# A change to a kernel

A Trainium2 kernel in raw Bass. Each change is traced through the code before it is run; then its result is given, and at the end why.

## The inputs

The reference program's inputs, by name, type and shape:

~~~text
x: float32 [16, 64, 512]
ctx_1024: float32 [16, 1601, 512]
mask_1x1xSxS2_ik0: int32 [1, 1, 64, 1601]
L0_xattn_w_q: float32 [512, 512]
L0_xattn_w_k: float32 [512, 512]
L0_xattn_w_v: float32 [512, 512]
L0_xattn_w_o: float32 [512, 512]
L0_attn_w_qkv: float32 [512, 1536]
L0_attn_b_qkv: float32 [1536]
L0_attn_a_q: float32 [32, 16]
L0_attn_b_q: float32 [16, 32]
L0_attn_a_v: float32 [32, 16]
L0_attn_b_v: float32 [16, 32]
L0_attn_w_proj: float32 [512, 512]
L0_attn_b_proj: float32 [512]
L0_ffn_wg1: float32 [512, 128]
L0_ffn_bg1: float32 [128]
L0_ffn_wg2: float32 [128, 40]
L0_ffn_bg2: float32 [40]
L0_ffn_We: float32 [20, 512, 512]
L0_ffn_be: float32 [20, 512]
~~~

## The kernel

This version passes the check below. Parts that the changes do not touch are left out, as marked.

~~~python
import concourse.bass as bass
from concourse import mybir
from contextlib import ExitStack
class Tally:
    def __init__(self, sem):
        self.sem, self.n = sem, 0
    def on(self, ins):
        self.n += 1
        ins.then_inc(self.sem, 1)
        return ins
def perceiver(nc, t, out):
    f32, f32r, i32, u32 = mybir.dt.float32, mybir.dt.float32r, mybir.dt.int32, mybir.dt.uint32
    ALU, ACT, AX = mybir.AluOpType, mybir.ActivationFunctionType, mybir.AxisListType
    NB, D, T, CW, PW, NC_, E, X8 = 16, 512, 1024, 400, 112, 5, 20, 15
    EPS = 1e-5
    SCALE = 32.0 ** -0.5
    R, X, EARLY, SPLIT, BLOCKS = 8, 11, 4, 9, 35
    LAST, LEAD = E + X8, 96
    root = ExitStack()
    with root:
        def sem(name):
            return root.enter_context(nc.semaphore(name))
        def sb(name, shape, dt=f32, es=root):
            return es.enter_context(nc.sbuf_tensor(name, shape, dt))
        banks = root.enter_context(nc.psum_tensor("bank", [128, 8, 512], f32))
# ... lines 26 to 106 left out
        be = sb("be", [128, D])
# ... lines 108 to 155 left out
        names = """d_cst d_x0 d_x1 d_ctx d_cap d_xn d_raw0 d_raw1 d_par
            v_own p_ids v_ids g_rstd v_mv v_var v_xn p_xt a_xt v_xt a_w v_w p_q a_q g_own g_zero
            a_ctx v_ctx p_k a_k v_k p_v a_v p_s v_max a_exp v_pt d_sh p_pv v_o v_cap v_cor a_cor v_rl g_pn v_dg p_dg  v_lora s_bar
            a_h v_h g_h p_o v_x1 s_redo v_r g_r g_ln a_nx p_n a_n v_n2 p_wl a_wl v_wl p_bl v_bl p_qd a_qd v_qd
# ... lines 160 to 163 left out
        S = {n: sem(n) for n in names}
# ... lines 165 to 170 left out
        BARRIER = 5
        REDONE = BARRIER + 16
        def mm3(pe, o, lhs, rhs, start, stop):
            pe.matmul(o, lhs[0], rhs[0], start=start, stop=False)
            pe.matmul(o, lhs[0], rhs[1], start=False, stop=False)
            return pe.matmul(o, lhs[1], rhs[0], start=False, stop=stop)
        def turn4(pe, bank, of, n=128):
            for k in range(4):
                last = pe.transpose(bank[0:n, k * 128:(k + 1) * 128], of(k), ident)
            return last
        def kview(bank):
            return bank[:, :].rearrange("p (k n) -> p k n", k=4)
        def made(n):
            return 25 * (n // 8) + (0, 4, 7, 10, 13, 16, 19, 22)[n % 8]
        def shared(n):
            return CW * (n % 8 + 1) % 128
        def tile_columns(v, k, j):
            m, at_key = divmod(128 * j, CW)
            c = LEAD + CW * (m % 2) + at_key if m % 2 == 0 or at_key + 128 <= CW else LEAD + at_key - CW
            return v[:, k, c:c + 128]
        def columns(n):
            return slice(LEAD + CW * (n % 2), LEAD + CW * (n % 2) + CW)
        def frame(p8):
            return pp[:, D * p8 + PW:D * p8 + D]
        def weight_columns(n, p8, i4):
            c = D * p8 + PW - CW * (n % 8) % 128 + 128 * i4
            return pp[:, c:c + 128]
# ... lines 198 to 203 left out
        def read_by(what, i):
            if what == "k":
                return S["v_k" if i % 2 else "a_k"], i // 2 + 1
            return S[{"q": "a_q", "v": "a_v", "e": "v_x1"}[what]], i + 1
        def at(what, i):
            return pb[use_of[what, i] % 3]
        def freed(what, i):
            n = use_of[what, i]
            return [read_by(*uses[n - 3])] if n >= 3 else []
        def early(v, i):
            return v[:, :, i % 2 * 128:(i % 2 + 1) * 128]
        def tensor(pe):
            pe.wait_ge(S["d_cst"], 16)
            pe.wait_ge(S["v_ids"], 1)
            pe.transpose(pb[7][0:NC_, 0:128], fl[:, 0:NC_], ident).then_inc(S["p_ids"], 1)
            def turn_x(i):
                pe.wait_ge(S["v_xn"], i + 1)
                if i >= 2:
                    pe.wait_ge(S["v_xt"], i - 1)
                turn4(pe, pb[5 + i % 2], lambda k: xn[:, i % 2, k * 128:(k + 1) * 128]).then_inc(S["p_xt"], 1)
            def queries(hf):
                pe.wait_ge(S["v_w"], 1)
                pe.wait_ge(S["v_xt"], 4 * hf + 4)
                for m in range(4):
                    for ready in freed("q", 4 * hf + m):
                        pe.wait_ge(*ready)
                    for k in range(4):
                        last = mm3(pe, at("q", 4 * hf + m)[:, :], [w[:, k, m * 128:(m + 1) * 128] for w in wh[0]],
                                   [v[:, k, :] for v in xt], k == 0, k == 3)
                    last.then_inc(S["p_q"], 1)
            def k_part(n, g):
                c = columns(n)
                pe.wait_ge(S["v_w"], 2)
                pe.wait_ge(S["v_ctx"], n + 1)
                for ready in freed("k", 4 * n + g):
                    pe.wait_ge(*ready)
                for k in range(4):
                    last = mm3(pe, at("k", 4 * n + g)[:, 0:CW], [w[:, k, g * 128:(g + 1) * 128] for w in wk],
                               [chi[:, k, c], clo[:, k, c]], k == 0, k == 3)
                last.then_inc(S["p_k"], 1)
            def v_part(n, j):
                pe.wait_ge(S["v_w"], 3)
                if j % 25 % 3 == 0 and j % 25 not in (0, 24):
                    pe.wait_ge(S["v_ctx"], n + 2)
                for ready in freed("v", j):
                    pe.wait_ge(*ready)
                for k in range(4):
                    last = mm3(pe, at("v", j)[:, :], [tile_columns(c, k, j % 25) for c in (chi, clo)],
                               [w[:, k, :] for w in wv], k == 0, k == 3)
                last.then_inc(S["p_v"], 1)
            def s_part(n, half):
                b = n % 16
                pe.wait_ge(S["a_k"], 2 * n + half + 1)
                pe.wait_ge(S["v_k"], 2 * n + half + 1)
                pe.wait_ge(S["a_q"], 4 * (b // 8) + 4)
                if 2 * n + half:
                    pe.wait_ge(S["v_max"], 8 * n + 4 * half)
                else:
                    pe.wait_ge(S["v_lora"], 2)
                    pe.wait_ge(S["v_xt"], 8)
                for c in range(2):
                    for j in range(4):
                        r = slice(32 * j, 32 * j + 32)
                        last = pe.matmul(scores[64 * c:64 * c + 64, j, :], qc[r, 2 * half + c, 64 * b:64 * b + 64],
                                         kk[r, 2 * half + c, :], start=True, stop=True)
                        if c:
                            last.then_inc(S["p_s"], 1)
            def pv_part(n, half):
                if half == 0:
                    pe.wait_ge(S["d_sh"], 256 * (n + 1))
                    pe.wait_ge(S["a_v"], made(n + 1))
                    if n:
                        pe.wait_ge(S["v_o"], n)
                for c in range(2):
                    for i4 in range(4):
                        for j in range(4):
                            g = 2 * half + c
                            last = pe.matmul(turned[32 * j:32 * j + 32, g, :].rearrange("p (a q) -> p a q", a=2),
                                             vv[:, (25 * (n // 8) + 3 * (n % 8) + i4) % 4, 128 * g + 32 * j:128 * g + 32 * j + 32],
                                             pt[:, 2 * c:2 * c + 2, i4, 128 * half + 32 * j:128 * half + 32 * j + 32],
                                             start=(i4 == 0), stop=(i4 == 3))
                last.then_inc(S["p_pv"], 1)
            def spread(n):
                pe.wait_ge(S["v_o"], n)
                for p8 in range(8):
                    half, j = divmod(p8, 4)
                    pe.wait_ge(S["v_dg"], 8 * (n - 16) + p8 + 1)
                    for c in range(2):
                        last = pe.matmul(spreads[32 * j:32 * j + 32, 2 * half + c, :], one32[:, :],
                                         zero[:, 64 * c:64 * c + 64], start=True, stop=True)
                    last.then_inc(S["p_dg"], 1)
            def out_product(i):
                for k in range(4):
                    last = mm3(pe, at("e", i)[:, :], [early(v, i)[:, k, :] for v in oh],
                               [v[:, k, :] for v in wh[0]], k == 0, k == 3)
                return last
            def early_out(i):
                pe.wait_ge(S["v_h"], i + 1)
                for ready in freed("e", i):
                    pe.wait_ge(*ready)
                out_product(i).then_inc(S["p_o"], 1)
            def redo():
                pe.drain().then_inc(S["s_redo"], 1)
                for i in range(EARLY):
                    pe.wait_ge(S["s_redo"], REDONE + 4 * i + 2)
                    out_product(i).then_inc(S["s_redo"], 1)
                pe.wait_ge(S["s_redo"], REDONE + 4 * EARLY)
            def cross(seg):
                for n in range(16 * seg, 16 * seg + NB):
                    old = n > 16 * seg
                    values = list(range(made(n), made(n + 1)))
                    if n:
                        for g in range(3):
                            k_part(n, g)
                    s_part(n, 0)
                    if n:
                        k_part(n, 3)
                    v_part(n, values[0])
                    s_part(n, 1)
                    v_part(n, values[1])
                    if old:
                        pv_part(n - 1, 0)
                        pv_part(n - 1, 1)
                    if old and seg:
                        spread(n - 1)
                    for j in values[2:]:
                        v_part(n, j)
                last = 16 * seg + NB - 1
                if not seg:
                    for i in range(EARLY):
                        early_out(i)
                for half in range(2):
                    pv_part(last, half)
                if seg:
                    spread(last)
            turn_x(0)
            turn_x(1)
            pe.wait_ge(S["v_ids"], 2)
            pe.matmul(pb[7][0:1, 0:10], fr[:, :], cst[0:NC_, 128:138], start=True, stop=True).then_inc(S["p_ids"], 1)
            turn_x(2)
            turn_x(3)
            pe.wait_ge(S["d_par"], 16)
            pe.wait_ge(S["v_ids"], 3)
            for j in range(2):
                last = pe.matmul(pb[7][:, j * 128:(j + 1) * 128], lora[:, 2 * j, :], lora[:, 2 * j + 1, :], start=True,
                                 stop=True)
            last.then_inc(S["p_ids"], 1)
            queries(0)
            turn_x(4)
            turn_x(5)
            k_part(0, 0)
            k_part(0, 1)
            turn_x(6)
            turn_x(7)
            k_part(0, 2)
            k_part(0, 3)
            queries(1)
            pe.wait_ge(S["v_ids"], 5)
            count = pe.value_load(ids[0:1, 5:6], min_val=1, max_val=5)
            cross(0)
            guards = []
            for seg in range(1, NC_):
                guards.append(pe.If(count > seg))
                guards[-1].__enter__()
                cross(seg)
            while guards:
                if len(guards) == 1:
                    redo()
                guards.pop().__exit__(None, None, None)
            pe.drain().then_inc(S["s_bar"], 1)
            def weight_lora(j, k):
                for g in range(4):
                    last = pe.matmul(pb[bank_of("wl", 4 * j + k)][:, g * 128:(g + 1) * 128],
                                     (raw[:, 1] if j else w2q_in)[:, g, k * 128:(k + 1) * 128], mbd[:, j, :], start=True,
                                     stop=True)
                last.then_inc(S["p_wl"], 1)
            def feature_major(m, hf, w, bank):
                for k in range(4):
                    last = mm3(pe, bank[:, :], [v[:, k, m * 128:(m + 1) * 128] for v in w],
                               [v[:, k, hf * 512:(hf + 1) * 512] for v in xu], k == 0, k == 3)
                return last
            def project(i, w, bank):
                for k in range(4):
                    last = mm3(pe, bank[:, :], [v[:, k, i * 128:(i + 1) * 128] for v in xu],
                               [v[:, k, :] for v in w], k == 0, k == 3)
                return last
            def out_tile(i):
                if i % 2:
                    pe.wait_ge(S["g_h"], i // 2 - 1)
                else:
                    pe.wait_ge(S["v_h"], EARLY + i // 2 - 1)
                pe.wait_ge(*before("o", i))
                project(i, wh[0], pb[bank_of("o", i)]).then_inc(S["p_o"], 1)
            def turn_norm(i):
                pe.wait_ge(S["a_nx"], i + 1)
                if i >= 2:
                    pe.wait_ge(S["v_n2"], i - 1)
                elif i == 1:
                    pe.wait_ge(S["v_wl"], 1)
                turn4(pe, pb[3 + i % 2], lambda k: xall[:, i, k * 128:(k + 1) * 128]).then_inc(S["p_n"], 1)
            def queries2(hf, m):
                pe.wait_ge(S["v_n2"], 4 * hf + 4)
                pe.wait_ge(S["v_wl"], 4)
                pe.wait_ge(*before("qd", 4 * hf + m))
                feature_major(m, hf, wh[1], pb[bank_of("qd", 4 * hf + m)]).then_inc(S["p_qd"], 1)
            def keys2(hf, m):
                pe.wait_ge(S["v_w2"], 1)
                pe.wait_ge(*before("kT", 4 * hf + m))
                feature_major(m, hf, wh[2], pb[bank_of("kT", 4 * hf + m)]).then_inc(S["p_kT"], 1)
            def values2(i):
                pe.wait_ge(S["v_wl"], 8)
                pe.wait_ge(*before("v2", i))
                project(i, wh[3], pb[bank_of("v2", i)]).then_inc(S["p_v2"], 1)
            pe.wait_ge(S["v_o"], NB)
            pe.wait_ge(d_raw[1], 32)
            for k in range(4):
                weight_lora(0, k)
            pe.wait_ge(S["s_bar"], BARRIER)
            out_tile(4)
            out_tile(5)
            turn_norm(0)
            turn_norm(1)
            pe.wait_ge(S["d_par"], 32)
            pe.wait_ge(S["v_wl"], 4)
            for c in range(8):
                last = pe.matmul(pb[6][:, c:c + 1], mbd[:, c // 4, :], bcol[:, c + c // 4 * 4:c + c // 4 * 4 + 1],
                                 start=True, stop=True)
            last.then_inc(S["p_bl"], 1)
            out_tile(6)
            turn_norm(2)
            turn_norm(3)
            out_tile(7)
            for m in range(4):
                queries2(0, m)
                if m < 2:
                    turn_norm(4 + 2 * m)
# ... lines 440 to 518 left out
            def gate_part(i, c):
                for k in range(4):
                    last = mm3(pe, pb[bank_of("g1", i)][:, c], [w[:, k, :] for w in g1],
                               [v[:, k, i * 512 + c.start:i * 512 + c.stop] for v in xu], k == 0, k == 3)
                return last
# ... lines 524 to 558 left out
            def biases(which):
                for i in which:
                    if i >= 3:
                        pe.wait_ge(S["v_y"], i - 2)
                    r = slice(32 * (i % 4), 32 * (i % 4) + E)
                    pe.matmul(pb[i % 3][:, :], gT[r, i // 4, :], be[r, :], start=True, stop=True).then_inc(S["p_be"], 1)
# ... lines 565 to 607 left out
        STEPS = len(beside)
# ... lines 609 to 619 left out
        def bank_of(what, i):
            return bank[what, i]
        def read(what, i):
            if what == "qd":
                return (S["a_qd"], i - 1) if i >= 4 else (S["v_qd" if i % 2 else "a_qd"], i // 2 + 1)
            name, base = done[what]
            return S[name], base + i + 1
        def before(what, i):
            n = place.index(((what, i), bank[what, i]))
            for use, b in reversed(place[:n]):
                if b == bank[what, i]:
                    return read(*use)
            return S["s_bar"], BARRIER
        def last_of(b):
            return read(*[use for use, at in place if at == b][-1])
        def we_split(eng, n):
            eng.wait_ge(S["a_we"], n + 1)
            if n:
                eng.wait_ge(S["v_we"], n)
            else:
                eng.wait_ge(S["g_we"], 1)
        def scalar(act):
            def copy(dst, src):
                return act.activation(dst, src, ACT.Copy)
            def weight_hi(dst, src, arrived):
                act.wait_ge(*arrived)
                copy(dst[0][:, :, :], src).then_inc(S["a_w"], 1)
            def out_weight_hi():
                act.wait_ge(S["p_q"], 8)
                act.wait_ge(d_raw[0], 48)
                copy(wh[0][0][:, :, :], wo_in[:, :, :]).then_inc(S["a_w"], 1)
            def turn_x(i):
                act.wait_ge(S["p_xt"], i + 1)
                if i >= 4:
                    act.wait_ge(S["p_q"], 4)
                copy(xt[0][:, :, (i % 4) * 128:(i % 4 + 1) * 128], kview(pb[5 + i % 2])).then_inc(S["a_xt"], 1)
            def context(n):
                act.wait_ge(S["d_ctx"], 16 * (n + 1))
                if n >= 2:
                    act.wait_ge(S["p_v"], made(n - 1))
                if n % 2 and shared(n):
                    copy(chi[:, :, LEAD - shared(n):LEAD], craw[:, :, CW - shared(n):CW])
                copy(chi[:, :, columns(n)], craw[:, :, :]).then_inc(S["a_ctx"], 1)
            def k_part(n, g):
                act.wait_ge(S["p_k"], 4 * n + g + 1)
                if n:
                    act.wait_ge(S["p_s"], 8 * (n - 1) + 4 * (g // 2) + 4)
                copy(kk[:, g, :], at("k", 4 * n + g)[:, 0:CW]).then_inc(S["a_k"], 1)
            def queries(hf):
                for m in range(4):
                    act.wait_ge(S["p_q"], 4 * hf + m + 1)
                    copy(qc[:, m, hf * 512:(hf + 1) * 512], at("q", 4 * hf + m)[:, :]).then_inc(S["a_q"], 1)
            def early_hi(i):
                dst = early(oh[0], i).rearrange("p c (b q) -> p c b q", b=2)
                return copy(dst, acct[:, 2 * i:2 * i + 2, :].rearrange("p b (c q) -> p c b q", c=4))
            def redo():
                act.drain().then_inc(S["s_redo"], 1)
                for i in range(EARLY):
                    act.wait_ge(S["s_redo"], REDONE + 4 * i)
                    early_hi(i).then_inc(S["s_redo"], 1)
# ... lines 680 to 698 left out
            def cross(seg):
                for n in range(16 * seg, 16 * seg + NB):
                    values = list(range(made(n), made(n + 1)))
                    if seg and n == 16 * seg:
                        context(n)
# ... lines 704 to 712 left out
                    exps(n, seg, 3)
                    value(n, values[0])
                    value(n, values[1])
                    for j in values[2:]:
                        value(n, j)
                    if n == 1:
                        out_weight_hi()
                    if not seg and 0 <= n - SPLIT < 2:
                        act.wait_ge(S["v_w"], 4)
                        act.wait_ge(S["v_o"], 2 * (n - SPLIT) + 2)
                        early_hi(n - SPLIT).then_inc(S["a_h"], 1)
# ... lines 724 to 756 left out
            def weight_lora(j, k):
                act.wait_ge(S["p_wl"], 4 * j + k + 1)
                copy(wh[1 + 2 * j][0][:, k, :], pb[bank_of("wl", 4 * j + k)][:, :]).then_inc(S["a_wl"], 1)
            def queries2(hf, m):
                act.wait_ge(S["p_qd"], 4 * hf + m + 1)
                act.wait_ge(S["v_bl"], 1)
                act.activation(q2[:, m, hf * 512:(hf + 1) * 512], pb[bank_of("qd", 4 * hf + m)][:, :], ACT.Identity,
                               bias=bl[:, m:m + 1]).then_inc(S["a_qd"], 1)
            def keys2(hf, m):
                act.wait_ge(S["p_kT"], 4 * hf + m + 1)
                act.activation(kT[:, m, hf * 512:(hf + 1) * 512], pb[bank_of("kT", 4 * hf + m)][:, :], ACT.Identity,
                               bias=bcol[:, 4 + m:5 + m]).then_inc(S["a_kT"], 1)
            def first_hi(i):
                dst = xu[0][:, :, i * 128:(i + 1) * 128].rearrange("p c (b q) -> p c b q", b=2)
                copy(dst, acct[:, 2 * i:2 * i + 2, :].rearrange("p b (c q) -> p c b q", c=4)).then_inc(S["a_h"], 1)
# ... lines 772 to 779 left out
            def norm_hi(i):
                act.wait_ge(S["p_n"], i + 1)
                copy(xu[0][:, :, i * 128:(i + 1) * 128], kview(pb[3 + i % 2])).then_inc(S["a_n"], 1)
# ... lines 783 to 813 left out
            def values2(i):
                act.wait_ge(S["p_v2"], i + 1)
                copy(v2[:, i, :], pb[bank_of("v2", i)][:, :]).then_inc(S["a_v2"], 1)
# ... lines 817 to 827 left out
            def gelu(hf):
                act.wait_ge(S["d_g1"], 32)
                act.wait_ge(S["p_g1"], hf + 1)
                act.wait_ge(S["p_sc"], 8)
                act.activation(hx[:, hf * 512:(hf + 1) * 512], pb[bank_of("g1", hf)][:, :], ACT.Gelu,
                               bias=gw[:, 20:21]).then_inc(S["a_gelu"], 1)
# ... lines 834 to 844 left out
            def norms(step):
                for i in range(8):
                    if norm_at[i] == step:
                        norm(8 + i, i, xall[:, i, :])
# ... lines 849 to 930 left out
        def vector(dve):
            own = Tally(S["v_own"])
            def rest(dst, src, hi):
                return dve.tensor_tensor(dst, src, hi.bitcast(f32), ALU.subtract)
            def weight_lo(dst, src, n):
                dve.wait_ge(S["a_w"], n)
                rest(dst[1][:, :, :], src, dst[0][:, :, :]).then_inc(S["v_w"], 1)
            def out_weight_lo():
                dve.wait_ge(S["a_w"], 4)
                rest(wh[0][1][:, :, :], wo_in[:, :, :], wh[0][0][:, :, :]).then_inc(S["v_w"], 1)
            def bn(i):
                own.on(dve.bn_stats(stats[:, i, :], x_sb[:, i, :]))
                dve.wait_ge(own.sem, own.n)
                return dve.bn_aggr(mv[:, i, :], stats[:, i, :])
            def variance(i, n):
                dve.wait_ge(own.sem, own.n)
                dve.tensor_scalar(rstd[:, i:i + n], mv[:, i:i + n, 1], EPS, None, ALU.add).then_inc(S["v_var"], 1)
            def norm(i, dst):
                return dve.tensor_scalar(dst, x_sb[:, i, :], mv[:, i, 0:1], rstd[:, i:i + 1], ALU.subtract, ALU.mult)
# ... lines 950 to 959 left out
            def scaled(i, n):
                dve.wait_ge(S["g_rstd"], i // 4 + 1)
                own.on(dve.tensor_scalar(rstd[:, i:i + n], rstd[:, i:i + n], rows[:, 1:2], None, ALU.mult))
                dve.wait_ge(own.sem, own.n)
            def apply_x(i):
                if i >= 2:
                    dve.wait_ge(S["p_xt"], i - 1)
                norm(i, xn[:, i % 2, :]).then_inc(S["v_xn"], 1)
            def turn_x(i):
                dve.wait_ge(S["a_xt"], i + 1)
                pv, c = kview(pb[5 + i % 2]), slice((i % 4) * 128, (i % 4 + 1) * 128)
                rest(xt[1][:, :, c], pv, xt[0][:, :, c]).then_inc(S["v_xt"], 1)
            def context(n):
                dve.wait_ge(S["a_ctx"], n + 1)
                c = columns(n)
                if n % 2 and shared(n):
                    ahead = slice(LEAD - shared(n), LEAD)
                    rest(clo[:, :, ahead], craw[:, :, CW - shared(n):CW], chi[:, :, ahead])
                rest(clo[:, :, c], craw[:, :, :], chi[:, :, c]).then_inc(S["v_ctx"], 1)
            def make_cap(seg):
                dve.wait_ge(S["d_cap"], 32 + 48 * (seg + 1))
                own.on(dve.tensor_scalar(cap[:, :], mski[:, :], 0.0, 1e9, ALU.not_equal, ALU.mult))
                dve.wait_ge(own.sem, own.n)
                dve.scalar_tensor_tensor(out=cap[:, :], in0=cap[:, :], scalar=-1e9, in1=excl[:, :], op0=ALU.add,
                                         op1=ALU.add).then_inc(S["v_cap"], 1)
            def k_part(n, g):
                dve.wait_ge(S["p_k"], 4 * n + g + 1)
                if n:
                    dve.wait_ge(S["p_s"], 8 * (n - 1) + 4 * (g // 2) + 4)
                dve.tensor_copy(kk[:, g, :], at("k", 4 * n + g)[:, 0:CW]).then_inc(S["v_k"], 1)
            def share(n, g, seg):
                b, s, c = n % 16, n % 2, slice(2 * g, 2 * g + 2)
                dve.wait_ge(S["a_exp"], 8 * n + 2 * g + 2)
                if seg:
                    dve.wait_ge(S["a_cor"], 4 * (n - 16) + g + 1)
                    own.on(dve.tensor_copy(nm[:, b, c], nmn[:, s, c]))
                    own.on(dve.tensor_tensor(cor[:, s, c], cor[:, s, c], ls[:, b, c], ALU.mult))
                    dve.wait_ge(own.sem, own.n)
                    own.on(dve.tensor_tensor(ls[:, b, c], lsn[:, s, c], cor[:, s, c], ALU.add))
                    dve.wait_ge(own.sem, own.n)
                dve.reciprocal(rl[:, s, c], ls[:, b, c]).then_inc(S["v_rl"], 1)
                if seg:
                    dve.wait_ge(S["v_rl"], 4 * n + g + 1)
                    own.on(dve.tensor_tensor(cor[:, s, c], cor[:, s, c], rl[:, s, c], ALU.mult))
                    dve.wait_ge(own.sem, own.n)
            def by_four(v):
                return v.rearrange("p (g q) -> p g q", g=4)
            def o_first(n):
                dve.wait_ge(S["p_pv"], 2 * n + 2)
                dve.tensor_copy(by_four(acct[:, n, :]), turned).then_inc(S["v_o"], 1)
            def o_more(n, b):
                s = n % 2
                for p8 in range(8):
                    k = 8 * (n - 16) + p8
                    if k:
                        dve.wait_ge(S["p_dg"], k)
                    dve.tensor_scalar(zero[:, :], ident, cor[:, s, p8:p8 + 1], None,
                                      ALU.mult).then_inc(S["v_dg"], 1)
                dve.wait_ge(S["p_dg"], 8 * (n - 15))
                own.on(dve.tensor_tensor(by_four(acct[:, b, :]), by_four(acct[:, b, :]), spreads, ALU.mult))
                dve.wait_ge(own.sem, own.n)
                dve.wait_ge(S["p_pv"], 2 * n + 2)
                dve.tensor_tensor(by_four(acct[:, b, :]), by_four(acct[:, b, :]), turned, ALU.add).then_inc(S["v_o"], 1)
            def early_lo(i):
                hi, lo = [early(v, i).rearrange("p c (b q) -> p c b q", b=2) for v in oh]
                return rest(lo, acct[:, 2 * i:2 * i + 2, :].rearrange("p b (c q) -> p c b q", c=4), hi)
            def early_add(i):
                return dve.tensor_tensor(x_sb[:, i, :], x_sb[:, i, :], at("e", i)[:, :], ALU.add)
            def redo():
                dve.drain().then_inc(S["s_redo"], 1)
                for i in range(EARLY):
                    dve.wait_ge(S["s_redo"], REDONE + 4 * i + 1)
                    early_lo(i).then_inc(S["s_redo"], 1)
                    dve.wait_ge(S["s_redo"], REDONE + 4 * i + 3)
                    early_add(i).then_inc(S["s_redo"], 1)
            def turn(n, p8):
                half, j = divmod(p8, 4)
                dve.wait_ge(S["g_pn"], 8 * n + p8 + 1)
                if n and p8 == 0:
                    dve.wait_ge(S["d_sh"], 256 * n)
                c = D * p8 + PW - CW * (n % 8) % 128
                dve.transpose(square[:, :, :, 32 * p8:32 * p8 + 32].rearrange("p o i x -> p i o x"),
                              pp[:, c:c + 512].rearrange("p (i o x) -> p i o x", i=4, o=4)).then_inc(S["v_pt"], 1)
            def maxima(n, seg, g):
                b, s = n - 16 * seg, n % 2
                for p8 in (2 * g, 2 * g + 1):
                    dve.wait_ge(S["p_s"], 8 * n + p8 + 1)
                    if n == 0:
                        dve.wait_ge(S["p_q"], 8)
                    dve.wait_ge(S["v_cap"], seg + 2)
                    dve.tensor_tensor_reduce(
                        out=frame(p8), in0=scores[:, p8 % 4, :], in1=cap[:, :], scale=-1.0,
                        scalar=nm[:, b, p8:p8 + 1] if seg else 3e38, op0=ALU.add, op1=ALU.min,
                        accum_out=nmn[:, s, p8:p8 + 1] if seg else nm[:, b, p8:p8 + 1]).then_inc(S["v_max"], 1)
                if seg:
                    c = slice(2 * g, 2 * g + 2)
                    dve.wait_ge(S["v_max"], 8 * n + 2 * g + 2)
                    dve.tensor_tensor(cor[:, s, c], nmn[:, s, c], nm[:, b, c], ALU.subtract).then_inc(S["v_cor"], 1)
            def cross(seg):
                first, last = 16 * seg, 16 * seg + NB - 1
                if seg:
                    context(first)
                    make_cap(seg)
                for n in range(first, last + 1):
                    old = n > first
                    if old:
                        for p8 in (5, 6, 7):
                            turn(n - 1, p8)
                    if n < last and n:
                        context(n + 1)
                    if n:
                        k_part(n, 1)
                    maxima(n, seg, 0)
                    maxima(n, seg, 1)
                    if n == 0:
                        context(1)
                    share(n, 0, seg)
                    if n:
                        k_part(n, 3)
                    share(n, 1, seg)
                    turn(n, 0)
                    turn(n, 1)
                    maxima(n, seg, 2)
                    maxima(n, seg, 3)
                    turn(n, 2)
                    share(n, 2, seg)
                    turn(n, 3)
                    share(n, 3, seg)
                    if old and seg:
                        o_more(n - 1, n - 1 - first)
                    elif old:
                        o_first(n - 1)
                    turn(n, 4)
                    if n == 1:
                        out_weight_lo()
                    if not seg and 0 <= n - 1 - SPLIT < 2:
                        dve.wait_ge(S["a_h"], n - SPLIT)
                        early_lo(n - 1 - SPLIT).then_inc(S["v_h"], 1)
                for p8 in (5, 6, 7):
                    turn(last, p8)
                if not seg:
                    for i in range(2):
                        dve.wait_ge(S["a_h"], i + 3)
                        early_lo(i + 2).then_inc(S["v_h"], 1)
                        dve.wait_ge(S["p_o"], i + 1)
                        early_add(i).then_inc(S["v_x1"], 1)
                    for i in range(2, EARLY):
                        dve.wait_ge(S["p_o"], i + 1)
                        early_add(i).then_inc(S["v_x1"], 1)
                if seg:
                    o_more(last, NB - 1)
                else:
                    o_first(last)
            dve.memset(fl[:, 0:1], 1.0)
            dve.wait_ge(d_x[0], 16)
            for i in range(4):
                own.on(bn(i))
            variance(0, 4)
            dve.wait_ge(S["d_cap"], 32)
            dve.tensor_reduce(cm[:, :], mska, AX.X, ALU.max, apply_absolute_value=True).then_inc(S["v_cap"], 1)
            dve.wait_ge(S["v_cap"], 1)
            own.on(dve.tensor_scalar(cm[:, :], cm[:, :], 0.0, None, ALU.not_equal))
            dve.wait_ge(own.sem, own.n)
            own.on(dve.tensor_reduce(rows[:, 0:1], cm[:, :], AX.X, ALU.max))
            dve.wait_ge(own.sem, own.n)
            dve.tensor_scalar(rows[:, 1:2], rows[:, 0:1], SCALE, None, ALU.mult)
            own.on(dve.tensor_scalar(rows[:, 2:3], rows[:, 0:1], -1.0, 1.0, ALU.mult, ALU.add))
            dve.wait_ge(own.sem, own.n)
            dve.tensor_scalar(fl[:, 1:NC_], cm[:, 1:NC_], rows[:, 2:3], None, ALU.max).then_inc(S["v_ids"], 1)
            scaled(0, 4)
            apply_x(0)
            apply_x(1)
            weight_lo(wh[0], raw[:, 0], 1)
            dve.wait_ge(S["p_ids"], 1)
            dve.tensor_reduce(fr[:, :], pb[7][0:NC_, 0:128], AX.X, ALU.max).then_inc(S["v_ids"], 1)
            for i in range(4):
                turn_x(i)
                if i < 2:
                    apply_x(i + 2)
                elif i == 2:
                    dve.wait_ge(S["p_ids"], 2)
                    dve.tensor_copy(frow[:, 0:10], pb[7][0:1, 0:10]).then_inc(S["v_ids"], 1)
            context(0)
            weight_lo(wk, raw[:, 1], 2)
            dve.wait_ge(S["v_ids"], 3)
            used()
            dve.wait_ge(d_x[1], 16)
            for i in range(4, 8):
                own.on(bn(i))
            variance(4, 4)
            scaled(4, 4)
            apply_x(4)
            apply_x(5)
            weight_lo(wv, raw[:, 0], 3)
            make_cap(0)
            dve.wait_ge(S["p_ids"], 3)
            for j in range(2):
                own.on(dve.tensor_tensor(mbd[:, j, :], pb[7][:, j * 128:(j + 1) * 128], cst[:, 256:384], ALU.mult))
            dve.wait_ge(own.sem, own.n)
            for j in range(2):
                dve.tensor_tensor(mbd[:, j, :], mbd[:, j, :], ident, ALU.add).then_inc(S["v_lora"], 1)
            turn_x(4)
            apply_x(6)
            turn_x(5)
            apply_x(7)
            k_part(0, 1)
            turn_x(6)
            turn_x(7)
            k_part(0, 3)
            dve.wait_ge(S["v_ids"], 5)
            count = dve.value_load(ids[0:1, 5:6], min_val=1, max_val=5)
            cross(0)
            guards = []
            for seg in range(1, NC_):
                guards.append(dve.If(count > seg))
                guards[-1].__enter__()
                cross(seg)
            while guards:
                if len(guards) == 1:
                    redo()
                guards.pop().__exit__(None, None, None)
            dve.drain().then_inc(S["s_bar"], 1)
            dve.wait_ge(S["s_bar"], BARRIER)
            own = Tally(S["v_mv"])
            def stat(i):
                own.on(dve.bn_stats(stats[:, i, :], x_sb[:, i, :]))
                dve.wait_ge(own.sem, own.n)
                own.on(dve.bn_aggr(mv[:, i, :], stats[:, i, :]))
                dve.wait_ge(own.sem, own.n)
                own.on(dve.tensor_scalar(rstd[:, i:i + 1], mv[:, i:i + 1, 1], EPS, None, ALU.add))
                dve.tensor_scalar(nbias[:, i:i + 1], mv[:, i:i + 1, 0], -1.0, None, ALU.mult).then_inc(S["v_r"], 1)
            def first_lo(i):
                dve.wait_ge(S["a_h"], i + 1)
                hi, lo = [v[:, :, i * 128:(i + 1) * 128].rearrange("p c (b q) -> p c b q", b=2) for v in xu]
                rest(lo, acct[:, 2 * i:2 * i + 2, :].rearrange("p b (c q) -> p c b q", c=4), hi).then_inc(S["v_h"], 1)
            def weight_lora(j, k):
                dve.wait_ge(S["a_wl"], 4 * j + k + 1)
                w = wh[1 + 2 * j]
                rest(w[1][:, k, :], pb[bank_of("wl", 4 * j + k)][:, :], w[0][:, k, :]).then_inc(S["v_wl"], 1)
            def queries2(hf, m):
                dve.wait_ge(S["p_qd"], 4 * hf + m + 1)
                dve.wait_ge(S["v_bl"], 1)
                dve.tensor_scalar(q2[:, m, hf * 512:(hf + 1) * 512], pb[bank_of("qd", 4 * hf + m)][:, :],
                                  bl[:, m:m + 1], None, ALU.add).then_inc(S["v_qd"], 1)
            def norm_lo(i):
                dve.wait_ge(S["a_n"], i + 1)
                c = slice(i * 128, (i + 1) * 128)
                rest(xu[1][:, :, c], kview(pb[3 + i % 2]), xu[0][:, :, c]).then_inc(S["v_n2"], 1)
            def weight2(j, n):
                dve.wait_ge(S["a_w2"], n)
                rest(wh[j][1][:, :, :], raw[:, 0], wh[j][0][:, :, :]).then_inc(S["v_w2"], 1)
            def out_add(i):
                dve.wait_ge(S["p_o"], i + 1)
                dve.tensor_tensor(x_sb[:, i, :], x_sb[:, i, :], pb[bank_of("o", i)][:, :], ALU.add).then_inc(S["v_x1"], 1)
                dve.wait_ge(S["v_x1"], i + 1)
                stat(i)
# ... lines 1216 to 1258 left out
            def norm2_lo(uses):
                for what, i in uses:
                    if what == "n2":
                        c = slice(i * 128, (i + 1) * 128)
                        dve.wait_ge(S["a_n2"], i + 1)
                        rest(xu[1][:, :, c], kview(pb[bank_of("n2", i)]), xu[0][:, :, c]).then_inc(S["v_n2"], 1)
# ... lines 1265 to 1299 left out
            def we_lo(n):
                dve.wait_ge(S["a_we"] if n < E else S["a_wx"], n + 1 if n < E else n - E + 1)
                for k in range(4):
                    ins = dve.tensor_tensor(wsplit[n % 3][1][:, k, :], wraws[n % R][:, k, :],
                                            wsplit[n % 3][0][:, k, :].bitcast(f32), ALU.subtract)
                ins.then_inc(S["v_we"] if n < E else S["v_wx"], 1)
            def chain(ins):
                own.on(ins)
                dve.wait_ge(own.sem, own.n)
# ... lines 1309 to 1390 left out
            def biases(which):
                for i in which:
                    dve.wait_ge(S["p_be"], i + 1)
                    dve.tensor_tensor(x_sb[:, i, :], x_sb[:, i, :], pb[i % 3][:, :], ALU.add).then_inc(S["v_y"], 1)
            biases(range(8))
            def turn_tokens(n):
                if n >= LAST:
                    return
                dve.wait_ge(S["a_xo"], n + 1)
                rest(xo[1][:, n % 2], kview(pb[5 + n % 2]), xo[0][:, n % 2]).then_inc(S["v_xo"], 1)
# ... lines 1401 to 1433 left out
            def alone(ins):
                own.on(ins)
                pool.wait_ge(own.sem, own.n)
            pool.memset(one32[:, :], 1.0).then_inc(S["g_zero"], 1)
            def power(i, n, ready, sem_):
                pool.wait_ge(*ready)
                pool.wait_ge(S["d_cst"], 16)
                pool.tensor_tensor(rstd[:, i:i + n], rstd[:, i:i + n], cst[:, 140:141].to_broadcast([128, n]),
                                   ALU.pow).then_inc(sem_, 1)
            def redo():
                pool.drain().then_inc(S["s_redo"], 1)
            def cross(seg):
                for n in range(16 * seg, 16 * seg + NB):
                    for p8 in range(8):
                        pool.wait_ge(S["v_rl"], 4 * n + p8 // 2 + 1)
                        pool.tensor_scalar(frame(p8), frame(p8), rl[:, n % 2, p8:p8 + 1], None,
                                           ALU.mult).then_inc(S["g_pn"], 1)
# ... lines 1451 to 1469 left out
            def first_lo(i):
                pool.wait_ge(S["a_h"], i + 1)
                hi, lo = [v[:, :, i * 128:(i + 1) * 128].rearrange("p c (b q) -> p c b q", b=2) for v in xu]
                pool.tensor_tensor(lo, acct[:, 2 * i:2 * i + 2, :].rearrange("p b (c q) -> p c b q", c=4),
                                   hi.bitcast(f32), ALU.subtract).then_inc(S["g_h"], 1)
            own = Tally(S["g_ln"])
            def factors(n, i):
                pool.wait_ge(S["v_r"], n + 1)
                alone(pool.tensor_tensor(rstd[:, i:i + 1], rstd[:, i:i + 1], cst[:, 140:141], ALU.pow))
                pool.tensor_tensor(nbias[:, i:i + 1], nbias[:, i:i + 1], rstd[:, i:i + 1],
                                   ALU.mult).then_inc(S["g_r"], 1)
# ... lines 1481 to 1491 left out
            for i in range(STEPS):
                for j in range(8):
                    if add_at[j] == i:
                        factors(8 + j, j)
                if i < 8:
                    pool.wait_ge(S["v_rl2"], i + 1)
                    for h in range(2):
                        pv = p2[i % 2][:, 4 * h:4 * h + 4].rearrange("p t b k -> p (t b) k")
                        pool.tensor_tensor(pv, pv, ls2[:, i % 3, 8 * h:8 * h + 8].unsqueeze(2).to_broadcast([128, 8, 64]),
                                           ALU.mult).then_inc(S["g_p2"], 1)
                if i in (6, 7):
                    pool.wait_ge(S["a_we"], 1)
                    pool.wait_ge(d_we[0], 16)
                    for k in (2 * (i - 6), 2 * (i - 6) + 1):
                        ins = pool.tensor_tensor(wsplit[0][1][:, k, :], wraws[0][:, k, :],
                                                 wsplit[0][0][:, k, :].bitcast(f32), ALU.subtract)
                    if i == 7:
                        ins.then_inc(S["g_we"], 1)
            pool.wait_ge(S["p_a2"], 8)
            pool.wait_ge(S["p_v2"], 8)
            pool.memset(xi[:, :, :], 0.0).then_inc(S["g_xi"], 1)
            pool.memset(gt[:, :, :], 0.0).then_inc(S["g_gt"], 1)
            pool.wait_ge(S["g_gt"], 1)
            pool.wait_ge(S["v_pre"], 1)
            alone(pool.tensor_tensor(sl2[:, :, :], m12[:, 0, :, :], m12[:, 1, :, :], ALU.add))
            pool.wait_ge(S["a_le"], 2)
            pool.wait_ge(S["v_sg"], 1)
            alone(pool.tensor_tensor(sl2[:, :, :], sl2[:, :, :], pr[:, :, :], ALU.mult))
            pool.tensor_tensor(gt[:, :, 0:E], sl2[:, :, :], sg[:, :].unsqueeze(2).to_broadcast([128, 8, E]),
                               ALU.mult).then_inc(S["g_gt"], 1)
            pool.wait_ge(S["v_ji"], 1)
            more = pool.value_load(ji[0:1, 15:16], min_val=0, max_val=X8)
            def load_tokens(n):
                if n >= X:
                    pool.wait_ge(S["p_xo"], n - X + 1)
                pool.indirect_dma_start(out=xi[:, n % X, :], out_offset=None, in_=t["xn"][:, :],
                                        in_offset=bass.IndirectOffsetOnAxis(ap=tok[:, n:n + 1], axis=0),
                                        bounds_check=2 * T + BLOCKS - 1, oob_is_err=False).then_inc(d_xi[n % X], 16)
            def block_of(n):
                if n + X - 1 <= E:
                    load_tokens(n + X - 1)
                elif n + X - 1 < LAST:
                    with pool.If(more > n + X - 2 - E):
                        load_tokens(n + X - 1)
                pool.wait_ge(S["a_y"], n + 1)
                pool.indirect_dma_start(out=t["ys"][:, :],
                                        out_offset=bass.IndirectOffsetOnAxis(ap=tok[:, n:n + 1], axis=0),
                                        in_=yo[n % 4], in_offset=None, bounds_check=2 * T + BLOCKS - 1,
                                        oob_is_err=False).then_inc(d_yo[n % 4], 16)
            pool.wait_ge(S["g_xi"], 1)
            pool.wait_ge(S["d_xn"], 272)
            pool.wait_ge(S["v_tok"], 1)
            for n in range(X - 1):
                load_tokens(n)
            for n in range(E):
                block_of(n)
            for j in range(X8):
                guards.append(pool.If(more > j))
                guards[-1].__enter__()
                block_of(E + j)
            while guards:
                guards.pop().__exit__(None, None, None)
        def sync(sp):
            sp.dma_start(cst[:, :], t["cst"]).then_inc(S["d_cst"], 16)
            sp.dma_start(lora[:, :, :], t["lora"]).then_inc(S["d_par"], 16)
            xv = t["x"].rearrange("(i b) q d -> i (b q) d", b=2)
            sp.dma_start(x_sb[:, 0:4, :], xv[0:4].rearrange("i p d -> p i d")).then_inc(d_x[0], 16)
            for h in range(2):
                sp.dma_start(mska[64 * h:64 * h + 64, :, :], t["rows"]).then_inc(S["d_cap"], 16)
            sp.wait_ge(S["d_cst"], 16)
            sp.dma_start(raw[:, 0], t["wq"]).then_inc(d_raw[0], 16)
            sp.wait_ge(d_x[0], 16)
            sp.dma_start(craw[:, :, :], t["ctx"][0, 0]).then_inc(S["d_ctx"], 16)
            sp.wait_ge(S["d_cap"], 32)
            sp.dma_start(raw[:, 1], t["wk"]).then_inc(d_raw[1], 16)
            sp.dma_start(x_sb[:, 4:8, :], xv[4:8].rearrange("i p d -> p i d")).then_inc(d_x[1], 16)
            def chunk_of(seg):
                return sp.value_load(ids[0:1, seg:seg + 1], min_val=0, max_val=4)
            def context(n, b, chunk):
                sp.wait_ge(S["v_ctx"], n)
                if n < NB:
                    sp.dma_start(craw[:, :, :], t["ctx"][b, 0]).then_inc(S["d_ctx"], 16)
                else:
                    sp.dma_start(craw[:, :, :], t["ctx"][b, bass.ds(chunk, 1)].rearrange(
                        "a p k n -> (a p) k n")).then_inc(S["d_ctx"], 16)
            def load_cap(chunk, seg):
                sp.wait_ge(S["v_max"], 128 * seg)
                sp.wait_ge(S["p_pv"], 32 * seg)
                for h in range(2):
                    sp.dma_start(mski[64 * h:64 * h + 64],
                                 t["mask"][bass.ds(chunk, 1)].rearrange("a q k -> (a q) k")).then_inc(S["d_cap"], 16)
                sp.dma_start(excl[:, :], t["excl"][bass.ds(chunk, 1)].rearrange(
                    "a q k -> (a q) k")).then_inc(S["d_cap"], 16)
            def shuffle(n):
                sp.wait_ge(S["v_pt"], 8 * n + 8)
                if n:
                    sp.wait_ge(S["p_pv"], 2 * n)
                for a in range(4):
                    for to in range(4):
                        sp.dma_start(pt[32 * to:32 * to + 32, a],
                                     square[32 * a:32 * a + 32, to]).then_inc(S["d_sh"], 16)
            def cross(seg, chunk):
                first, last = 16 * seg, 16 * seg + NB - 1
                if seg == 1:
                    sp.wait_ge(S["p_o"], EARLY)
                if seg:
                    context(first, 0, chunk)
                    load_cap(chunk, seg)
                context(first + 1, 1, chunk)
                if seg == 0:
                    sp.wait_ge(S["v_w"], 3)
                    sp.dma_start(wo_in[:, :, :], t["wo"]).then_inc(d_raw[0], 16)
                for n in range(first, last + 1):
                    if n > first:
                        shuffle(n - 1)
                    if n + 2 <= last:
                        context(n + 2, n + 2 - first, chunk)
                shuffle(last)
            for h in range(2):
                sp.dma_start(mski[64 * h:64 * h + 64], t["mask"][0]).then_inc(S["d_cap"], 16)
            sp.dma_start(excl[:, :], t["excl"][0]).then_inc(S["d_cap"], 16)
            sp.wait_ge(S["v_w"], 1)
            sp.dma_start(raw[:, 0], t["wv"]).then_inc(d_raw[0], 16)
            sp.wait_ge(S["v_ids"], 5)
            count = sp.value_load(ids[0:1, 5:6], min_val=1, max_val=5)
            cross(0, 0)
            guards = []
            for seg in range(1, NC_):
                guards.append(sp.If(count > seg))
                guards[-1].__enter__()
                cross(seg, chunk_of(seg))
            while guards:
                if len(guards) == 1:
                    sp.drain().then_inc(S["s_redo"], 1)
                    sp.wait_ge(S["s_redo"], BARRIER)
                    sp.dma_start(x_sb[:, 0:EARLY, :], xv[0:EARLY].rearrange("i p d -> p i d")).then_inc(S["s_redo"], 16)
                guards.pop().__exit__(None, None, None)
            sp.dma_start(w2q_in, t["w2q"]).then_inc(d_raw[1], 16)
            sp.drain().then_inc(S["s_bar"], 1)
            sp.wait_ge(S["s_bar"], BARRIER)
            sp.dma_start(raw[:, 0], t["w2k"]).then_inc(d_raw[0], 16)
            sp.dma_start(bro[:, :], t["bro"]).then_inc(S["d_par"], 16)
            sp.dma_start(gw[:, :], t["wg2"]).then_inc(S["d_g1"], 16)
            sp.wait_ge(S["p_wl"], 4)
            sp.dma_start(raw[:, 1], t["w2v"]).then_inc(d_raw[1], 16)
            sp.wait_ge(S["v_w2"], 1)
            sp.dma_start(raw[:, 0], t["wproj"]).then_inc(d_raw[0], 16)
            def load_weight(n):
                if n >= LAST:
                    return
                r = n % R
                if n == 0:
                    sp.wait_ge(S["v_w2"], 2)
                elif n < 6:
                    sp.wait_ge(S["p_a2"], 8)
                elif n < R:
                    sp.wait_ge(S["p_tab"], 1)
                    sp.wait_ge(d_xi[1], 16)
                else:
                    we_split(sp, n - R) if n - R < E else sp.wait_ge(S["v_wx"], n - R - E + 1)
                if n < E:
                    sp.dma_start(wraws[r], t["We"][n].rearrange("k p n -> p k n")).then_inc(d_we[r], 16)
                else:
                    expert = sp.value_load(ji[0:1, n - E:n - E + 1], min_val=0, max_val=E - 1)
                    sp.dma_start(wraws[r], t["We"][bass.ds(expert, 1)].rearrange(
                        "a k p n -> p (a k) n")).then_inc(d_we[r], 16)
            sp.wait_ge(S["p_n"], 8)
            sp.dma_start(g1raw, t["wg1"]).then_inc(S["d_g1"], 16)
            def store_rows(i):
                sp.wait_ge(S["a_nx"], 8 + i + 1)
                for c in range(2):
                    sp.dma_start(t["xn"][c * T + i * 128:c * T + (i + 1) * 128, :], xall[:, i, :]).then_inc(S["d_xn"], 16)
            load_weight(0)
            for i in range(4):
                store_rows(i)
            load_weight(1)
            for j in range(4):
                sp.dma_start(be[32 * j:32 * j + E, :], t["be"]).then_inc(S["d_gate"], 16)
            sp.dma_start(cs2[:, :], t["cs2"]).then_inc(S["d_gate"], 16)
            for n in range(2, 6):
                load_weight(n)
            for i in range(4, 8):
                store_rows(i)
            sp.wait_ge(S["g_xi"], 1)
            sp.dma_start(t["xn"][2 * T:2 * T + BLOCKS, :], xi[0:BLOCKS, 0, :]).then_inc(S["d_xn"], 16)
            for n in (R, 6, 7, R + 1, R + 2):
                load_weight(n)
            def if_more(j, fn, n):
                if n >= LAST:
                    return
                if j < 0:
                    fn(n)
                else:
                    with sp.If(more > j):
                        fn(n)
            def block_of(n):
                if n:
                    if_more(n + 2 + R - E, load_weight, n + 2 + R)
                if n >= E:
                    sp.nop()
            def stores(last):
                for n in range(last - 4, last):
                    sp.wait_ge(d_yo[n % 4], 16 * (n // 4 + 1))
            sp.wait_ge(S["v_ji"], 1)
            more = sp.value_load(ji[0:1, 15:16], min_val=0, max_val=X8)
            for n in range(E):
                block_of(n)
            for j in range(X8):
                guards.append(sp.If(more > j))
                guards[-1].__enter__()
                block_of(E + j)
            stores(LAST)
            for j in range(X8 - 1, -1, -1):
                guards.pop().__exit__(None, None, None)
                with sp.Else():
                    stores(E + j)
            for i in range(8):
                sp.dma_start(yga[:, i], t["ys"][0:2 * T, :].rearrange("(c i p) n -> i p c n", c=2, i=8)[i]).then_inc(
                    d_ga[i], 16)
            for i in range(8):
                sp.wait_ge(S["v_out"], 2 * i + 2)
# ... lines 1713 to 1720 left out
def kernel(**inputs):
# ... lines 1722 to 1726 left out
    NC, CW, K = 5, 400, 1601
    lead = NC * CW - K
    def kmajor(w):
        return w.reshape(4, 128, -1).transpose(1, 0, 2)
# ... lines 1731 to 1765 left out
    lora = _np.stack([_np.tile(v["L0_attn_a_q"].T, (1, 4)), _np.tile(v["L0_attn_b_q"], (1, 4)),
                      _np.tile(v["L0_attn_a_v"].T, (1, 4)), _np.tile(v["L0_attn_b_v"], (1, 4))], 1)
# ... lines 1768 to 1792 left out
    for name, a in arrays.items():
        a = _np.ascontiguousarray(a)
        fed[f"in_{name}"] = a
        t[name] = nc.dram_tensor(f"in_{name}", a.shape, _mybir.dt.from_np(a.dtype), kind="ExternalInput").ap()
    for name, shape in (("xn", (2048 + 35, 512)), ("ys", (2048 + 35, 512))):
        t[name] = nc.dram_tensor(f"scratch_{name}", shape, _mybir.dt.float32, kind="Internal").ap()
    out = nc.dram_tensor("out_0_dram", (16, 64, 512), _mybir.dt.float32, kind="ExternalOutput").ap()
# ... lines 1800 to 1803 left out
~~~

## The check

Each version is built for the chip and then run in the instruction-level simulator with its race detector on. The run must end, and the outputs must be finite and agree with the reference within bounds. A version can fail by a data race, a semaphore race, a deadlock, NaN or inf, wrong values, a read of memory that it has not written, or a refusal by the build. The simulator fills memory that was never written with NaN and refuses most reads of bytes that still belong to an earlier tile. The race detector takes semaphore waits and drains, with what follows from them, as order. Queue order serves between TensorE's matmuls and transposes, except in the row-tile case below; on another engine it does not order a compute instruction's write after an earlier compute instruction's read, whatever the distance. It also counts as data races, when nothing orders them, two engines on one PSUM bank and 32-partition quadrant, reads included; two matmuls from different row tiles of one tiling mode into one bank and quadrant; and two Pool instructions in which different Q7 cores both read or both write the same 16 partitions, the cores being counted from each operand's start partition. A wait on an engine's compute instruction covers its earlier compute instructions. Most reads of SBUF or PSUM bytes last written under another tensor's name are refused, padding included.

## Change 1, to the kernel above

~~~diff
--- before.py
+++ after.py
@@ -320,13 +320,12 @@
                         k_part(n, 3)
                     v_part(n, values[0])
                     s_part(n, 1)
-                    v_part(n, values[1])
                     if old:
                         pv_part(n - 1, 0)
                         pv_part(n - 1, 1)
                     if old and seg:
                         spread(n - 1)
-                    for j in values[2:]:
+                    for j in values[1:]:
                         v_part(n, j)
                 last = 16 * seg + NB - 1
                 if not seg:
@@ -1599,7 +1598,6 @@
                     load_cap(chunk, seg)
                 context(first + 1, 1, chunk)
                 if seg == 0:
-                    sp.wait_ge(S["v_w"], 3)
                     sp.dma_start(wo_in[:, :, :], t["wo"]).then_inc(d_raw[0], 16)
                 for n in range(first, last + 1):
                     if n > first:
~~~

### Trace

1. The hunks, in order.
 - Hunk 1, PE `cross`: `v_part(n, values[1])` moves from before `pv_part(n - 1, ...)` (and `spread`) to after it, at the head of `for j in values[1:]`. It touches `pb` banks, `p_v`, `p_pv`, `a_v`, `d_sh`, `v_o`.
 - Hunk 2, SP `cross`, seg 0: `sp.wait_ge(S["v_w"], 3)` goes from before the DMA of `t["wo"]` into `wo_in`, which increments `d_raw[0]`.

2. Hunk 1, values. `made` gives 0, 4, 7, 10, 13, 16, 19, 22, 25, so n=0 has values 0..3, n=1 has 4..6, n=7 has 22..24, n=15 has 47..49. The order of `v_part` calls among themselves and against `k_part` does not change: n=1 still uses the `pb` banks as k0, k1, k2, k3, v4, v5, v6. `pv_part` writes `turned` and `spread` writes `spreads`; neither calls `at(...)`. The rotation behind `freed`, `use_of[what, i] % 3`, therefore still fits the PE's order.

3. Hunk 1: can the earlier `pv_part` deadlock? At n=1 it waits `d_sh` 256, `a_v` 4 and, since `n` is 0 inside, no `v_o`. `d_sh` 256 comes from `shuffle(0)`, which needs `v_pt` 8, ending with `turn(0, 7)` at the start of DVE's n=1 trip. Those need `g_pn` 8, fed by `v_rl` of n=0. `a_v` 4 is values 0..3, issued on PE in trip 0. At n=8, `pv_part(7, 0)` asks `a_v` 25 and `v_o` 7; both concern earlier trips. At n=15, `pv_part(14, 0)` asks `a_v` 47, again below value 48, the moved one. None of these waits needs `p_v` of the moved part. The bodies of ACT `value` and `exps` are left out, but printed ACT order calls `exps(n, seg, 3)` before `value(n, values[0])`, and both `s_part` calls remain ahead.

4. Hunk 1: did a reader rely on `p_pv` covering the moved matmuls? `shuffle` waits `p_pv` for `pt`, which `pv_part` reads. `o_first` waits it for `turned`. `load_cap` waits `p_pv` 32*seg after a whole segment. The rewrite of `chi` waits `p_v` at `made(n - 1)`, and DVE's `clo` rewrite follows through `a_ctx`. These counts still name the same values; the move closes.

5. Hunk 2: what are the increments of `d_raw[0]`? `wq` into `raw[:, 0]` gives 16; after `sp.wait_ge(S["v_w"], 1)`, `wv` into `raw[:, 0]` gives 32; `wo` gives 48. The printed reader `act.wait_ge(d_raw[0], 48)` is in `out_weight_hi`. The split of `wv` uses `weight_hi(dst, src, arrived)` with `act.wait_ge(*arrived)`; its call is left out, but DVE's `weight_lo(wv, raw[:, 0], 3)` waits `a_w` 3 and reads that buffer, so the arrival of `wv` is the count 32 on this semaphore.

6. Does another SP wait still put `wv`'s arrival before the issue of `wo`? Between the two DMAs SP keeps `wait_ge(S["v_ids"], 5)` and, through `context(1, 1, 0)`, `wait_ge(S["v_ctx"], 1)`. `v_ctx` 1 is `context(0)` on DVE, which stands before `weight_lo(wk, ..., 2)`. DVE reaches `v_ids` 3 before that too, and calls `used()` before `weight_lo(wv, ..., 3)`. The body of `used` is left out; in the printed order nothing ties it to `wv`. Being on the same SP queue is no order: the Trainium skill's DMA page says completion is not FIFO per issuing engine.

7. Consequence. `wv` and `wo` can now be in flight together on one semaphore. From 16, part of `wv`'s sixteen increments plus early increments of `wo` can reach 32. The DMA page warns of exactly this: two DMAs sharing one semaphore let a wait for the first pass before its data has landed. The wait at 32 can thus be met by different increments. The removed `v_w` 3 had closed this, since it follows ACT's copy of `wv`.

8. Is there also a data race? The declaration of `wo_in` is left out. Were it a view of `raw[:, 0]`, the `wo` write would overlap the `wv` write and its two readers. The separate name and its three-index use suggest storage of its own, so this stays open. Even with its own storage, ACT's read of `raw[:, 0]` loses its certain order after the `wv` write, but through the mixed count.

9. Does the older content of `wh[0]` matter? `out_weight_hi` still waits `p_q` 8 and `d_raw[0]` 48, and 48 needs all three DMAs in full. That use closes.

10. Weighing: the move on PE holds. The dropped wait leaves the count 32 of `d_raw[0]` reachable by a mixture of `wv` and `wo` increments, whatever the storage of `wo_in`. The forecast is a semaphore race; a data race on `raw[:, 0]` ranks second, depending on an unseen declaration.

Verdict before the run: it fails with a semaphore race (chance of passing: 7 in 100).

### Result

The version failed with a semaphore race.

~~~text
SemaphoreRace: SP (I-81) increments semaphore 106:d_raw0 from 32 to 48 and is not ordered after Activation (I-4480)'s wait for it >= 32, which can be met by SP (I-68) (incremented it to 32) and also by this update: on hardware the wait may pass after either.
~~~

## Trying a fix

Step 7 found this fault. SP I-81 is the `wo` DMA (32 to 48), I-68 the `wv` DMA (to 32), and I-4480 likely ACT's `weight_hi` wait for `wv`. One repair is to order I-81's increments after that wait or after the counted ones; `v_w` 3 also covers both reads of `raw[:, 0]`.

~~~diff
--- before.py
+++ after.py
@@ -1599,4 +1599,5 @@
                 context(first + 1, 1, chunk)
                 if seg == 0:
+                    sp.wait_ge(S["v_w"], 3)
                     sp.dma_start(wo_in[:, :, :], t["wo"]).then_inc(d_raw[0], 16)
                 for n in range(first, last + 1):
~~~

`v_w` 3 comes from `weight_lo(wv, raw[:, 0], 3)`, which follows ACT's split and so its wait for 32. No increment for `wo` can then fill that count. DVE reaches it before `cross(0)`, so the wait closes no cycle. The moved `v_part` keeps its bank order and stays. The remaining risk is a slot wait in the left-out `value` body, which the first message may have hidden. Chance of passing: 92 in 100.

The patched version passed the check.

The run confirms that the restored `v_w` 3 cures the semaphore race; the patched version was not run on a chip. It takes back hunk 2, so the `wo` load no longer overlaps the split of `wv`. SP could wait for `d_raw[0]` 32 instead, which was not tested and rests on `wo_in`'s left-out storage. The PE move stays and passed together with this wait. That I-4480 waits for `wv` remains likely, since that call is left out.

## Why change 1 failed

The rule is the check's semaphore race: a later increment must be ordered after the wait, or after the increments that the wait counted. Before the change `v_w` 3 gave the first order, since DVE's `weight_lo` for `wv` waits `a_w` 3.

A chip can be harmed (not run): by the Trainium skill's DMA page on shared semaphores, ACT could read `raw[:, 0]` with part of `wv` missing.

The trace in hindsight. The forecast was right. Steps 5 to 7 decided it: the counts, the lost wait and the mixed count. Steps 3, 5, 6 and 8 lean on left-out lines and say so. The runs do not settle the doubt about `wo_in`'s storage; the patched version keeps the PE move and passes.

To carry over. When a change drops a wait before a DMA that shares a completion semaphore with an earlier DMA, check that its increments are still ordered after every wait on the earlier count, or after the increments that such a wait counts.
